# A change to a kernel

A Trainium2 kernel in raw Bass. Each change is traced through the code before it is run; then its result is given, and at the end why.

## The inputs

From the reference program:

~~~python
kernel_name = 'mk_decoder_postln_d2_seqx_r8_653d2b'
~~~

The reference program's inputs, by name, type and shape:

~~~text
x: float32 [4, 256, 256]
ctx_512: float32 [4, 256, 64]
L0_attn_q_a_w: float32 [256, 192]
L0_attn_q_a_ln_w: float32 [192]
L0_attn_q_b_w: float32 [192, 6144]
L0_attn_kv_a_w: float32 [256, 128]
L0_attn_kv_a_ln_w: float32 [64]
L0_attn_kv_b_w: float32 [64, 8192]
L0_attn_o_w: float32 [4096, 256]
L0_xattn_Wq: float32 [64, 64]
L0_xattn_Wk: float32 [64, 64]
L0_xattn_gamma_raw: float32 []
L0_ffn_Wr: float32 [256, 7]
L0_ffn_br: float32 [7]
L0_ffn_gate_bias: float32 [7]
L0_ffn_Wup: float32 [7, 256, 256]
L0_ffn_bup: float32 [7, 256]
L0_ffn_Wgate: float32 [7, 256, 256]
L0_ffn_bgate: float32 [7, 256]
L0_ffn_Wdown: float32 [7, 256, 256]
L0_ffn_bdown: float32 [7, 256]
L0_ffn_Wsu: float32 [256, 256]
L0_ffn_bsu: float32 [256]
L0_ffn_Wsg: float32 [256, 256]
L0_ffn_bsg: float32 [256]
L0_ffn_Wsd: float32 [256, 256]
L0_ffn_bsd: float32 [256]
L1_attn_Wqkv: float32 [256, 768]
L1_attn_bqkv: float32 [768]
L1_attn_Wout: float32 [256, 256]
L1_attn_bout: float32 [256]
L1_xattn_W_k: float32 [64, 64]
L1_xattn_b_k: float32 [64]
L1_xattn_ln_gamma: float32 [256]
L1_xattn_ln_beta: float32 [256]
L1_ffn_w_gate: float32 [1024, 256]
L1_ffn_w_up: float32 [1024, 256]
L1_ffn_w_down: float32 [256, 1024]
~~~

## The kernel

This version passes the check below. Parts that the changes do not touch are left out, as marked.

~~~python
from collections import defaultdict, deque
from contextlib import ExitStack
from dataclasses import dataclass
import numpy as np
import concourse.bass as bass
from concourse import mybir
F32 = mybir.dt.float32
F32R = mybir.dt.float32r
U32 = mybir.dt.uint32
I32 = mybir.dt.int32
ALU = mybir.AluOpType
ACT = mybir.ActivationFunctionType
AX = mybir.AxisListType.X
P = 128
B, S, D = 4, 256, 256
T = B * S
NT = T // P
TB = S // P
DC = D // P
HALF = 512
NHALF = T // HALF
TH = HALF // P
CTX = 64
NH, QLR, KVLR, DR, DN, DV = 32, 192, 64, 64, 128, 128
QREST = QLR - P
DQK = DN + DR
GH = 4
NG = NH // GH
NEG = -1.0e30
Q0 = KVLR + DR
# ... lines 31 to 36 left out
HV1 = HD1 + 1
HK1 = 64
HEADS_PER_TILE = P // HK1
MAX1, LATE1, END1 = 3 * HD1, 3 * HD1 + 2, 3 * HD1 + 3
T1 = H1 // HEADS_PER_TILE
G1 = H1 // GH
N_PROBS, N_QT, N_QK1 = 8, 4, 5
F_LATE = 4
MASKED1 = -10000.0 * HD1 ** 0.5
BIAS_ROWS = (0, 32)
HID = 1024
HT = HID // P
MT = 2
NU = NHALF * HT // MT
# ... lines 51 to 61 left out
def plain(ap):
    return ap.bitcast(F32)
class Signal:
    def __init__(self, sem, keys):
        self.sem = sem
        self.at = {key: n + 1 for n, key in enumerate(keys)}
# ... lines 68 to 71 left out
        self.sem, self.n = sem, 0
# ... lines 73 to 82 left out
    def wait_ge(self, sem, value):
        if self.seen.get(id(sem), 0) < value:
            self.engine.wait_ge(sem, value)
            self.seen[id(sem)] = value
class Turns:
    def __init__(self):
        self.place, self.before, self.latest = {}, {}, {}
# ... lines 90 to 94 left out
class By:
    step: tuple
    engine: str
@dataclass(frozen=True)
class Hold:
    ring: str
    turn: tuple
    left: By
    places: tuple = None
class Plan:
# ... lines 105 to 111 left out
    def stage(self, step, parts, *needs, holds=(), ahead=0.0, items=1):
        self.parts[step], self.ahead[step], self.items[step] = [], ahead, items
        for part in parts.split(","):
            engine, us = part.split()
            engine, _, table = engine.partition(":")
            self.parts[step].append((engine, float(us), table))
        self.needs[step] = [n if isinstance(n, By) else By(n, self.LAST) for n in needs]
        self.holds[step] = list(holds)
    LAST = "last"
    def levels(self):
        after = defaultdict(list)
        missing = {step: len(needs) for step, needs in self.needs.items()}
        for step, needs in self.needs.items():
# ... lines 125 to 137 left out
        for step in reversed(sequence):
# ... lines 139 to 155 left out
    def arrange(self):
# ... lines 157 to 160 left out
        while waiting or running:
# ... lines 162 to 179 left out
            at, _, before = running.pop(step)
# ... lines 181 to 199 left out
def halves(h):
    return (2 * h, 2 * h + 1)
# ... lines 202 to 220 left out
def stages_before(n, i):
    before = unit_readers(n - 2)
    return before[i] if unit_parts(n) == 3 else sorted(set(sum(before, [])))
def make_plan():
    plan = Plan({"bank": range(8), "probs": range(N_PROBS), "probsT": range(6), "soft": range(14), "stat": range(5),
                 "rope": range(3), "qT": range(N_QT), "ctx": range(2), "u_pair": range(2),
                 "g_pair": range(2), "g1": range(2 + HT - F_LATE), "qk1": range(N_QK1), "top1": range(3), "rope1": range(1),
                 "ctx1": range(2)})
    stage = plan.stage
    def bank(*turn, left, places=None):
        return Hold("bank", turn, By(*left), places)
    for name, issue, move in (("low", 1.0, 0.9), ("xT0", 0.5, 1.4), ("xT1", 0.5, 1.4), ("const", 2.0, 0.9), ("identity", 0.5, 0.2), ("x", 0.5, 2.8),
                              ("ctx", 0.5, 0.7), ("xattn", 3.4, 0.4), ("attn1", 3.8, 2.2), ("router", 4.5, 0.4)):
        stage(("load", name), f"SP {issue}, DMA {move}, WAY 2", *[("zero",)] if name == "router" else [])
    stage(("zero",), "POOL 1.5")
    for n in range(N_UNITS):
        if n < 2:
            needs = []
        elif n - 2 < U_EXPERT:
            needs = [("w_q", n - 2), ("w_v", n - 2)]
        else:
            needs = [("split", n - 2, i) for i in range(unit_parts(n - 2))]
        stage(("load", n), "SP 3.6, DMA 3.8, WAY 2" if n < U_EXPERT else "SP 1.5, DMA 2.2, WAY 2", *needs)
        if n >= U_EXPERT:
            for i in range(unit_parts(n)):
                us = (0.63, 1.35) if unit_parts(n) == 3 else (1.5, 3.5)
                stage(("split", n, i), "ACT {}, POOL {}".format(*us), ("load", n), *stages_before(n, i))
    stage(("split", "router", 0), "ACT 0.2, POOL 0.3", ("load", "router"))
    stage(("consts",), "ACT 2.5, DVE 1.1", ("load", "attn1"), ("load", "identity"), ("zero",), By(("down_T", 1), "ACT"))
    for h in range(NHALF):
        stage(("down", h), "PE 4.5, ACT 3, DVE 2.4", ("load", f"xT{h}"), ("load", "low"),
              holds=[bank("low", t, left=(("down", h), "ACT" if t % 2 == 0 else "DVE")) for t in range(h * TH, (h + 1) * TH)]
              + [Hold("stat", ("down", h), By(("down_scale", h), "ACT"))], items=4)
        stage(("down_root", h), "DVE 2.7", ("down", h))
        stage(("down_rope", h), "POOL 2.5", ("down", h), ("load", "const"))
        stage(("down_scale", h), "POOL 1.3, ACT 1.5, DVE 0.9", ("down_root", h), ("load", "const"), items=4)
        stage(("down_T", h), "PE 1.9, ACT 1.8, DVE 1.4", ("down_scale", h), ("down_rope", h), ("load", "identity"),
              holds=[bank("qaT", h, c, left=(("down_T", h), "DVE")) for c in range(2)]
              + [bank("keyT", h, left=(("down_T", h), "ACT"))], items=3)
# ... lines 260 to 273 stand in the diff
                stage(("q_lat", n, g, p), "ACT 1.2", By(q, "PE"))
        for b in range(B):
            for half in range(2):
                heads = (2 * half, 2 * half + 1)
                stage(("s", b, g, half), "PE 1.31, DVE 1.22, ACT:exp 1.8", ("q", b // 2, g, half), ("q_lat", b // 2, g, half),
                      ("key_swap", b // 2), *[By(("s", b - 1, g, half), "PE")] if b % 2 else [],
                      holds=[bank("s", b, g, h, left=(("s", b, g, half), "DVE")) for h in heads]
                      + [Hold("probs", ("s", b, g, h), By(("pT", b, g, half), "PE")) for h in heads]
                      + [Hold("soft", (b, g, h), By(("norm", b, g, half), "POOL")) for h in heads], items=2)
                stage(("norm", b, g, half), "DVE 0.3, POOL 1.65", ("s", b, g, half), items=2)
                stage(("pT", b, g, half), "PE 0.66, ACT 0.8", ("norm", b, g, half),
                      holds=[bank("pT", b, g, h, left=(("pT", b, g, half), "ACT")) for h in heads]
                      + [Hold("probsT", (b, g, h), By(("pv", b, g), "PE")) for h in heads], items=2)
# ... lines 287 to 308 left out
    def stat(step, reader, engine="ACT"):
        return Hold("stat", step, By(reader, engine))
    def transposed(tag, b, last, *needs):
        step = ("xT", tag, b)
# ... lines 313 to 402 left out
    for h in range(NHALF):
        for m in range(HT):
# ... lines 405 to 408 left out
            stage(("f_split", h, m), "ACT 0.55, DVE 0.75", ("f_up", h, m),
                  holds=[Hold("g1", (h, m), By(("f_down", h, m), "PE"), (0, 1)) if (h, m) < (NHALF - 1, F_LATE) else
                         Hold("g1", (h, m), By(("f_end", NHALF - 1), "PE"), (2 + m - F_LATE,))])
            if (h, m) < (NHALF - 1, F_LATE):
                stage(("f_down", h, m), "PE 1.42", ("f_split", h, m), ("split", u, 2), *[("f_down", h, m - 1)] if m else [],
                      holds=[bank("f_down", h, i, left=(("out_stats", b), "DVE")) for i, b in enumerate(halves(h)) if m == 0])
# ... lines 415 to 417 left out
              ("f_down", NHALF - 1, F_LATE - 1), *[By(("f_end", i - 1), "PE")] if i else [])
    for b in range(B):
        stage(("out_stats", b), "DVE 1.9, POOL 2.0", ("f_end", b % 2) if b // 2 == NHALF - 1 else ("f_down", 0, HT - 1),
              holds=[stat(("out_stats", b), ("out_norm", b), "DVE")])
        stage(("out_norm", b), "DVE 0.65, SP 0.5", ("out_stats", b))
    return plan.arrange()
NORM_AFTER = {"att_stats": "att_norm", "att_mix": "mix_norm", "exp_stats": "exp_norm", "bi_stats": "bi_norm",
              "sim_mix": "ffn_norm"}
PLAN = make_plan()
ORDER = PLAN.order
def build(nc, a, out_dram):
    with ExitStack() as ctx:
        write_program(nc, ctx, a, out_dram)
def write_program(nc, ctx, a, out_dram):
    def room(side="left"):
        stack = ctx.enter_context(ExitStack())
        def sb(name, shape, dt=F32):
            return stack.enter_context(nc.sbuf_tensor(name, shape, dt, side=side))
        return stack, sb
    def several(sb, name, n, shape, dt=F32):
# ... lines 438 to 443 left out
    _, sb = room()
    ident = sb("identity", [P, P])
    iota = sb("iota", [P, NE])
    x = sb("x", [P, NT, D])
    y = sb("y", [P, NT, D])
    xT = sb("xT_plain", [P, DC, T])
    xT_pair = pair(sb, "xT", [P, DC, T])
    qaT = xT_pair
    ctxT = sb("ctxT", [CTX, T])
    kv_tok = sb("kv_tok", [P, NT, CTX])
# ... lines 454 to 460 stand in the diff
    w_router = pair(sb, "w_router", [P, DC, NE])
    w_router_in = sb("w_router_in", [P, DC, NE])
    router_rows = sb("router_rows", [P, 2, NE])
    b_down = sb("b_down", [NE, D])
# ... lines 465 to 469 left out
    probs_e = sb("probs_e", [P, NT, NE])
# ... lines 471 to 473 left out
    bias1 = sb("bias1", [P, 4 * D], F32R)
    ones1 = sb("ones1", [P, P], F32R)
# ... lines 476 to 480 left out
    heads0, sb = room()
# ... lines 482 to 488 left out
    keyT = several(sb0, "keyT", 2, [P, T])
    qk_x = sb0("qk_x", [CTX, 2, T])
    sim_buf = several(sb0, "sim", 2, [P, 3, S])
    best = several(sb0, "best", 2, [P, 8])
    w_qk_x = sb0("w_qk_x", [CTX, 2, CTX])
    w_kv_x = sb0("w_kv_x", [CTX, CTX])
    kv_bias_col = sb0("kv_bias_col", [CTX, 1])
    kv_bias_row = sb0("kv_bias_row", [P, CTX])
    start, sb = room()
    w_down0 = sb("w_down0", [P, DC, KVLR + DR + QLR])
    rope0 = sb("rope0", [P, TB, 2, DR])
    q_ln = sb("q_ln", [P, 2])
    kv_ln = sb("kv_ln", [P, KVLR])
    low = sb("low", [P, NT, Q0 + QLR + QREST])
    sums = sb("sums", [P, NHALF, 2, TH])
    start.close()
    qT = several(sb0, "qT", N_QT, [P, 2, HALF])
    rope_buf2 = sb0("rope_buf2", [P, 2, HALF])
    front0.close()
    moe, sb = room("right")
    u_pair = pairs(sb, "u_pair", 2, [P, DC, HALF])
    g_pair = pairs(sb, "g_pair", 2, [P, DC, HALF])
    heads0.close()
    _, sb = room()
# ... lines 513 to 523 left out
    _, sb = room("right")
# ... lines 525 to 544 left out
    def signal(name, keys):
        names.append(name)
        return Signal(ctx.enter_context(nc.semaphore(name)), list(keys))
# ... lines 548 to 559 left out
        return signal.sem, max(signal.at[k] for k in keys)
    tiles_of = {h: range(h * TH, (h + 1) * TH) for h in range(NHALF)}
    keys = keys_in_order_of("PE")
    low_ready = signal("low_ready", [t for h, in keys("down") for t in tiles_of[h]])
# ... lines 564 to 600 left out
    lowT_hi = signal("lowT_hi", keys("down_T", (0, 1, "key")))
# ... lines 602 to 604 left out
    q_lat = signal("q_lat", keys("q_lat"))
# ... lines 606 to 640 left out
    qaT_lo = signal("qaT_lo", keys("down_T", range(2)))
# ... lines 642 to 677 left out
    keys = keys_in_order_of("POOL")
    key_rot = signal("key_rot", [h for h, in keys("down_rope")])
    q_twice = signal("q_twice", [t for h, in keys("down_scale") for t in tiles_of[h]])
    rot_lo = signal("rot_lo", keys("w_q"))
    q_rot = signal("q_rot", keys("q"))
    normed = signal("normed", heads(keys, "norm"))
    newton = signal("newton", [s for s in ORDER["POOL"] if s in seeded.at])
    zeroed = signal("zeroed", [s[0] for s in ORDER["POOL"] if s[0] in ("zero", "rows1", "late_rows1")])
    gated = signal("gated", keys("e_gate", range(DC)))
    qk_roped = signal("qk_roped", keys("qkv"))
    qk_lo = signal("qk_lo", keys("qk_split", "qk"))
    split_lo = signal("split_lo", keys("split"))
    own_dve, own_pool = (ctx.enter_context(nc.semaphore(n)) for n in ("own_dve", "own_pool"))
    names += ["own_dve", "own_pool"]
    def dma_semaphore(name):
        names.append(name)
        return ctx.enter_context(nc.semaphore(name))
    loaded = {n: dma_semaphore(f"loaded_{n}") for n in
              ("xT0", "xT1", "low", "const", "identity", "x", "ctx", "xattn", "attn1", "router")}
    raw_loaded = [[dma_semaphore(f"raw{i}_{part}") for part in "ab"] for i in range(2)]
    key_swapped = [dma_semaphore(f"key_swapped{h}") for h in range(NHALF)]
    q_swapped_at = [dma_semaphore(f"q_swapped{i}") for i in range(N_QT)]
    top_landed_at = [dma_semaphore(f"top_landed{i}") for i in range(3)]
    stored = [dma_semaphore(f"stored{b}") for b in range(B)]
    N_LOADS = {"xT0": 1, "xT1": 1, "low": 2, "const": 5, "identity": 1, "x": 1, "ctx": 1, "xattn": 6, "attn1": 9, "router": 10}
    def landed(name):
        return loaded[name], 16 * N_LOADS[name]
    def top_landed(b, g):
        place = top1_turns.place[b, g]
        rank = [k for k in keys_in_order_of("SP")("top_T") if top1_turns.place[k] == place].index((b, g))
        return top_landed_at[place], 16 * 2 * HEADS_PER_TILE * (rank + 1)
    def q_swapped(n, g, p):
        place = qT_turns.place[n, g, p]
        rank = [k for k in keys_in_order_of("SP")("q") if qT_turns.place[k] == place].index((n, g, p))
        return q_swapped_at[place], 16 * len(SWAPS) * (rank + 1)
    def qT_free(n, g, p):
        before = qT_turns.before[n, g, p]
        if before is None:
            return []
        n, g, p = before
        return [latest(scored, [(b, g, 2 * p + j) for b in halves(n) for j in range(2)])]
    UNIT_LOADS = [(5, 2)] * NG + [(3, 0)] * NE + [(1, 0)] + [(3, 0)] * NU
    def raw_landed(n, part=0):
# ... lines 721 to 727 stand in the diff
                o.rearrange("p (h n) -> p h n", h=GH))
    N_Q = 2 * GH * P
    SWAPS = [(at + i * DR // 2, at + (1 - i) * DR // 2) for at in (0, DR) for i in range(2)]
    def turned_rows(j):
        return (slice(KVLR, P), slice(0, KVLR)) if j == 0 else (slice(0, DR), slice(DR, P))
# ... lines 733 to 774 left out
    def cols(b):
        return slice(b * S, (b + 1) * S)
# ... lines 777 to 801 left out
    def bank_of(turn):
        return bank[banks.place[turn]]
    def bank_free(turn):
        before = banks.before[turn]
        return [] if before is None else [bank_left(before)]
    def probs_free(turn):
        before = in_probs.before[turn]
# ... lines 809 to 816 left out
    def probsT_free(turn):
        before = in_probsT.before[turn]
# ... lines 819 to 821 left out
    def qk1_free(b, g):
        before = qk1_turns.before[b, g]
        return [] if before is None else [latest(st1_ready, [(before[0], GH * before[1] + h) for h in range(GH)])]
    def soft_free(turn):
        before = in_soft.before[turn]
# ... lines 827 to 843 left out
    def free(turns, turn, signal, tail=()):
        before = turns.before[turn]
# ... lines 846 to 852 left out
    def tensor_program(t):
        w = Waits(t)
        def mm(out, lhsT, rhs, start=True, stop=True, shared=False):
            return t.matmul(out, lhsT, rhs, start=start, stop=stop, skip_group_check=shared)
# ... lines 857 to 864 left out
        def transpose(out, in_):
            rows = in_.shape[0]
            return t.transpose(out, in_, ident[0:rows, 0:rows])
        def wait_bank(turn):
            for s in bank_free(turn):
                w.wait_ge(*s)
            return bank_of(turn)
        for step in ORDER["PE"]:
            name, *k = step
            if name == "down":
                h, = k
                for tile in tiles_of[h]:
                    w.wait_ge(*landed(f"xT{h}"))
                    w.wait_ge(*landed("low"))
                    out = wait_bank(("low", tile))[:, 0:Q0 + QLR]
                    mm(out, xT[:, 0, tile * P:(tile + 1) * P], w_down0[:, 0, :], True, False)
                    mm(out, xT[:, 1, tile * P:(tile + 1) * P], w_down0[:, 1, :], False, True).then_inc(low_ready.sem, 1)
            elif name == "down_T":
                h, = k
                w.wait_ge(*landed("identity"))
                for c in range(2):
                    out = wait_bank(("qaT", h, c))
                    for i, tile in enumerate(tiles_of[h]):
                        w.wait_ge(*q_scaled[tile])
                        w.wait_ge(*q_twice[tile])
                        ins = transpose(out[:, i * P:(i + 1) * P], low[:, tile, Q0 + c * P:Q0 + (c + 1) * P])
# ... lines 891 to 893 left out
                for i, tile in enumerate(tiles_of[h]):
# ... lines 895 to 897 left out
            elif name == "w_q":
                g, = k
                nope, k_lat, _, _, _ = group_raw(g)
# ... lines 901 to 909 stand in the diff
                _, _, _, v_lat, o = group_raw(g)
                w.wait_ge(*raw_landed(g, 1))
                out = wait_bank(("vo", g))
                for i in range(GH):
                    ins = mm(out[i % 2 * KVLR:(i % 2 + 1) * KVLR, i // 2 * D:(i // 2 + 1) * D],
                             v_lat[:, i, :], o[:, i, :], shared=True)
                ins.then_inc(vo_ready.sem, 1)
            elif name == "q":
                n, g, p = k
                w_q = group_q(g)
# ... lines 920 to 927 stand in the diff
                    first, rest = (w_q[:, c, kind, 2 * p:2 * p + 2, :] for c in range(2))
                    mm3(out, first, qaT[:, 0, at], True, False)
                    mm(out, rest.hi, qaT.hi[:, 1, at], False, False)
                    mm(out, rest.hi, qaT.lo[:, 1, at], False, True).then_inc(q_ready.sem, 1)
            elif name == "s":
# ... lines 933 to 939 left out
                for j in range(2):
# ... lines 941 to 943 left out
                    mm(out[:, S:S + P], q[:, j, at:at + P], keys_b[:, 0:P]).then_inc(scored.sem, 1)
# ... lines 945 to 953 left out
            elif name == "pv":
# ... lines 955 to 958 left out
                for h in range(GH):
# ... lines 960 to 963 left out
                    mm(out[:, P:S], key_tok[:, t1, 0:KVLR], p[:, S:S + P], False, True, True).then_inc(pv_ready.sem, 1)
# ... lines 965 to 974 left out
            elif name == "adj_qk":
                i, = k
                w.wait_ge(*landed("xattn"))
                w.wait_ge(*landed("ctx"))
                for h in range(NHALF):
                    out = wait_bank(("adj_qk", i, h))[0:CTX, :]
                    mm(out, w_qk_x[:, i, :], ctxT[:, h * HALF:(h + 1) * HALF]).then_inc(adj_qk_ready.sem, 1)
            elif name == "adj_sim":
# ... lines 983 to 985 left out
                for i, tile in enumerate(batch_tiles(b)):
                    out = wait_bank(("adj_sim", b, i))[:, 0:S]
                    mm(out, qk_x[:, 0, tile * P:(tile + 1) * P], qk_x[:, 1, cols(b)]).then_inc(sim_ready.sem, 1)
# ... lines 989 to 997 left out
            elif name == "ctx_tok":
                w.wait_ge(*landed("xattn"))
                w.wait_ge(*landed("ctx"))
# ... lines 1001 to 1004 left out
            elif name == "ctx_T":
                for h in range(NHALF):
                    out = wait_bank(("ctx_T", h))[0:CTX, :]
                    mm(out, w_kv_x[:, :], ctxT[:, h * HALF:(h + 1) * HALF]).then_inc(ctx_T_ready.sem, 1)
            elif name == "xT":
# ... lines 1010 to 1012 left out
                out = wait_bank(("xT", tag, b))
# ... lines 1014 to 1017 left out
            elif name == "route_lin":
                h, = k
                w.wait_ge(*split_lo["router", 0])
                w.wait_ge(*latest(xT_lo, [("experts", b) for b in halves(h)]))
# ... lines 1022 to 1057 left out
            elif name == "e_down":
# ... lines 1059 to 1062 left out
                if e == E_ROUTED:
                    w.wait_ge(*route_T_copied[h,])
                    w.wait_ge(*landed("router"))
# ... lines 1066 to 1073 left out
            elif name == "qkv":
# ... lines 1075 to 1077 left out
                w.wait_ge(*xT_lo["attn1", b])
# ... lines 1079 to 1084 left out
            elif name == "v1":
# ... lines 1086 to 1088 left out
                w.wait_ge(*xT_lo["attn1", b])
# ... lines 1090 to 1167 left out
            elif name == "out1":
                b, = k
                w.wait_ge(*ctx1_T_copied[b,])
                w.wait_ge(*landed("attn1"))
# ... lines 1172 to 1195 left out
            elif name == "f_up":
                h, m = k
                u, at, rows = h * (HT // MT) + m // MT, slice(h * HALF, (h + 1) * HALF), slice(m % MT * P, (m % MT + 1) * P)
                w_gu, _ = ffn_w(u)
# ... lines 1200 to 1207 left out
            elif name == "f_down":
                h, m = k
                u = h * (HT // MT) + m // MT
                _, w_dn = ffn_w(u)
# ... lines 1212 to 1232 left out
    def scalar_program(s):
# ... lines 1234 to 1245 left out
        for step in ORDER["ACT"]:
            name, *k = step
            if name == "down":
                h, = k
                for tile in tiles_of[h][::2]:
                    src = bank_of(("low", tile))
                    w.wait_ge(*low_ready[tile])
                    copy(low[:, tile, 0:Q0 + QLR], src[:, 0:Q0 + QLR]).then_inc(low_even.sem, 1)
# ... lines 1254 to 1268 left out
            elif name == "down_T":
                h, = k
                at = slice(h * HALF, (h + 1) * HALF)
                w.wait_ge(*landed("const"))
# ... lines 1273 to 1277 left out
            elif name == "consts":
                bias_in = y[:, 0:4, :].rearrange("p t d -> p (t d)")
                w.wait_ge(*landed("attn1"))
                w.wait_ge(*landed("identity"))
                w.wait_ge(*zeroed["zero"])
# ... lines 1283 to 1287 left out
            elif name == "w_q":
                g, = k
                _, _, rot, _, _ = group_raw(g)
                w_q = group_q(g)
# ... lines 1292 to 1294 left out
                copy(w_q.hi[:, :, 1, :, :], rot).then_inc(rot_hi.sem, 1)
                w.wait_ge(*absorbed[g,])
                out = bank_of(("absorb", g))[:, :].rearrange("p (c h d) -> p c h d", c=2, h=GH)
                copy(w_q.hi[:, :, 0, :, :], out).then_inc(abs_hi.sem, 1)
            elif name == "w_v":
# ... lines 1300 to 1303 left out
                copy(group_out(g).hi, bank_of(("vo", g))[:, :].rearrange("p (j n) -> p j n", n=D)).then_inc(vo_hi.sem, 1)
# ... lines 1305 to 1338 left out
            elif name == "adj_gate":
                w.wait_ge(*landed("xattn"))
# ... lines 1341 to 1361 left out
            elif name == "xT":
# ... lines 1363 to 1367 left out
                copy(dst[:, :, cols(b)],
                     bank_of(("xT", tag, b))[:, :].rearrange("p (c s) -> p c s", s=S)).then_inc(xT_hi.sem, 1)
            elif name == "split":
                unit, i = k
                if unit == "router":
                    w.wait_ge(*landed("router"))
# ... lines 1374 to 1455 left out
            elif name == "top_T":
                b, g = k
                w.wait_ge(*topT_ready[b, g])
                if top1_turns.before[b, g] is not None:
                    w.wait_ge(*top_landed(*top1_turns.before[b, g]))
# ... lines 1461 to 1525 left out
    def vector_program(v):
        w, own = Waits(v), Own(own_dve)
# ... lines 1528 to 1552 left out
        def statistics(step, tiles, eps=LN_EPS):
            place = in_stat.place[step]
            before = in_stat.before[step]
            if before is not None and before[0] in NORM_AFTER:
                last = halves(before[1])[-1] if before[0] == "exp_stats" else before[1]
                w.wait_ge(*x_normed[NORM_AFTER[before[0]], last])
            elif before is not None and before in seeded.at:
                w.wait_ge(*newton[before])
# ... lines 1561 to 1578 left out
        for step in ORDER["DVE"]:
            name, *k = step
            if name == "down":
                h, = k
                for tile in tiles_of[h][1::2]:
                    w.wait_ge(*low_ready[tile])
                    v.tensor_copy(low[:, tile, 0:Q0 + QLR],
                                  bank_of(("low", tile))[:, 0:Q0 + QLR]).then_inc(low_odd.sem, 1)
# ... lines 1587 to 1602 left out
            elif name == "down_scale":
# ... lines 1604 to 1606 left out
                w.wait_ge(*landed("const"))
# ... lines 1608 to 1610 left out
            elif name == "down_T":
                h, = k
                at = slice(h * HALF, (h + 1) * HALF)
                w.wait_ge(*zeroed["zero"])
                for c in range(2):
                    n = (P, QREST)[c]
                    w.wait_ge(*lowT_hi[h, c])
                    stt(qaT.lo[0:n, c, at], bank_of(("qaT", h, c))[0:n, :], q_ln[0:n, c:c + 1],
                        plain(qaT.hi[0:n, c, at]), ALU.mult, ALU.subtract).then_inc(qaT_lo.sem, 1)
# ... lines 1620 to 1624 left out
            elif name == "w_q":
                g, = k
                _, _, rot, _, _ = group_raw(g)
                w_q = group_q(g)
                w.wait_ge(*rot_hi[g,])
                twice = w_q.hi[QREST:, 1, 1, :, :]
                tt(twice, rot[QREST:, 1, :, :], plain(twice), ALU.subtract).then_inc(rot_rest.sem, 1)
                out = bank_of(("absorb", g))[:, :].rearrange("p (c h d) -> p c h d", c=2, h=GH)
                w.wait_ge(*abs_hi[g,])
                tt(w_q.lo[:, 0, 0, :, :], out[:, 0, :, :], plain(w_q.hi[:, 0, 0, :, :]), ALU.subtract)
                twice = w_q.hi[QREST:, 1, 0, :, :]
                tt(twice, out[QREST:, 1, :, :], plain(twice), ALU.subtract).then_inc(abs_rest.sem, 1)
            elif name == "w_v":
                g, = k
                w_out = group_out(g)
                w.wait_ge(*vo_hi[g,])
                tt(w_out.lo, bank_of(("vo", g))[:, :].rearrange("p (j n) -> p j n", n=D), plain(w_out.hi),
                   ALU.subtract).then_inc(vo_lo.sem, 1)
            elif name == "q":
                n, g, p = k
                rp = rope_buf[rope_turns.place[n, g, p]]
                src = bank_of(("q", n, g, p, "rot"))[:, :].rearrange("p (b s) -> p b s", s=S)
                w.wait_ge(*q_ready[n, g, p, "rot"])
                for left in free(rope_turns, (n, g, p), q_rot):
                    w.wait_ge(*left)
                for kind, done in ((1, rope_sin), (0, rope_cos)):
                    tt(rp[:, kind, :].rearrange("p (b s) -> p b s", s=S), src,
                       rope0_T[:, kind, :].unsqueeze(1).to_broadcast([P, HALF // S, S]), ALU.mult).then_inc(done.sem, 1)
# ... lines 1653 to 1675 left out
            elif name == "out":
                b, g = k
                w.wait_ge(*out_ready[b, g])
                w.wait_ge(*landed("x"))
# ... lines 1680 to 1720 left out
            elif name == "ctx_tok":
                w.wait_ge(*ctx_tok_ready[0])
                w.wait_ge(*landed("xattn"))
                tt(kv_tok[:, :, :], bank_of(("ctx_tok",))[:, :].rearrange("p (t d) -> p t d", d=CTX),
                   kv_bias_row[:, :].unsqueeze(1).to_broadcast([P, NT, CTX]), ALU.add).then_inc(kv_tok_done.sem, 1)
            elif name == "xT":
                tag, b = k
                if tag != "bilinear":
                    w.wait_ge(*xT_hi[tag, b])
                    tt(xT_pair.lo[:, :, cols(b)], bank_of(("xT", tag, b))[:, :].rearrange("p (c s) -> p c s", s=S),
                       plain(xT_pair.hi[:, :, cols(b)]), ALU.subtract).then_inc(xT_lo.sem, 1)
# ... lines 1732 to 1744 left out
            elif name == "route_gate":
# ... lines 1746 to 1750 left out
                w.wait_ge(*landed("router"))
# ... lines 1752 to 1771 left out
            elif name == "route_soft":
                h, = k
                rt, st = router_buf[h], rt_stat[h]
                gate, _, pick, tmp = (rt[:, i, :, :] for i in range(4))
# ... lines 1776 to 1826 left out
            elif name == "qkv":
# ... lines 1828 to 1832 left out
                w.wait_ge(*landed("attn1"))
# ... lines 1834 to 1886 left out
            elif name == "sim_stats":
                b, = k
                w.wait_ge(*bi_sim_ready[b,])
                w.wait_ge(*landed("attn1"))
# ... lines 1891 to 1921 left out
            elif name == "f_split":
# ... lines 1923 to 1925 left out
                tt(gp.lo[:, :], probs[in_probs.place["f_up", h, m]][:, :], plain(gp.hi[:, :]), ALU.subtract).then_inc(f_g_lo.sem, 1)
# ... lines 1927 to 1940 left out
    def pool_program(g_):
        w, own = Waits(g_), Own(own_pool)
# ... lines 1943 to 1946 left out
        def reciprocal_root(step):
            place, n = in_stat.place[step], len(tiles_of[0]) if step[0] == "exp_stats" else TB
            ve, r, s_ = (stat[place][:, j, 0:n] for j in range(3))
            w.wait_ge(*zeroed["zero"])
# ... lines 1951 to 1975 left out
        def done(step):
# ... lines 1977 to 1979 left out
            return {
                "zero": lambda: zeroed[name], "rows1": lambda: zeroed[name], "late_rows1": lambda: zeroed[name],
                "down_rope": lambda: key_rot[k[0]], "down_scale": lambda: q_twice[tiles_of[k[0]][-1]],
                "w_q": lambda: rot_lo[tuple(k)], "q": lambda: q_rot[tuple(k)],
# ... lines 1984 to 1986 left out
        step = None
        for next_step in ORDER["POOL"]:
            before, step = step, next_step
            name, *k = step
            if before is not None and "q" in (name, before[0]):
                w.wait_ge(*done(before))
            if name == "zero":
                own(g_.memset(plain(qaT.lo[:, 1, :]), 0.0))
                own(g_.memset(plain(bias1[:, :]), 0.0))
                own(g_.memset(plain(ones1[:, :]), 1.0))
                own(g_.memset(power[:, :], -0.5))
                own(g_.memset(w_router_in[:, :, :], 0.0))
                g_.memset(router_rows[:, :, :], 0.0).then_inc(zeroed.sem, 1)
            elif name == "down_rope":
                h, = k
                tiles = tiles_of[h]
                for tile in tiles:
                    w.wait_ge(*(low_odd if tile % 2 else low_even)[tile])
                w.wait_ge(*landed("const"))
                at, hd = slice(tiles[0], tiles[0] + TH), DR // 2
                rot = low[:, at, KVLR:Q0].rearrange("p (b t) d -> p b t d", t=TB)
# ... lines 2008 to 2023 left out
            elif name == "w_q":
                g, = k
                _, _, rot, _, _ = group_raw(g)
                w_q = group_q(g)
                w.wait_ge(*rot_hi[g,])
                tt(w_q.lo[:, 0, 1, :, :], rot[:, 0, :, :], plain(w_q.hi[:, 0, 1, :, :]), ALU.subtract).then_inc(rot_lo.sem, 1)
# ... lines 2030 to 2046 left out
            elif name == "split":
                unit, i = k
                w.wait_ge(*split_hi[unit, i])
                if unit == "router":
                    tt(w_router.lo[:, :, :], w_router_in[:, :, :], plain(w_router.hi[:, :, :]), ALU.subtract).then_inc(split_lo.sem, 1)
                else:
# ... lines 2053 to 2055 left out
                    tt(dst.lo, src, plain(dst.hi), ALU.subtract).then_inc(split_lo.sem, 1)
# ... lines 2057 to 2063 left out
            elif name == "rows1":
# ... lines 2065 to 2075 left out
                g_.memset(plain(k_rows[:, 1, :, LATE1:END1]), 1.0).then_inc(zeroed.sem, 1)
# ... lines 2077 to 2099 left out
    def sync_program(q):
        w = Waits(q)
        def load(name, pairs):
            for dst, src in pairs:
                q.dma_start(dst, src).then_inc(loaded[name], 16)
        def load_unit(n):
            part_a, part_b = raw_loaded[n % 2]
            if n < U_EXPERT:
                nope, k_lat, rot, v_lat, o = group_raw(n)
                h = slice(n * GH, (n + 1) * GH)
                q.dma_start(nope, a["w_nopeT"][:, h, :]).then_inc(part_a, 16)
                q.dma_start(k_lat, a["w_k_latT"][:, h, :]).then_inc(part_a, 16)
                q.dma_start(rot[:, 0, :, :], a["w_rot"][0:P, h, :]).then_inc(part_a, 16)
                for at in (0, QREST):
                    q.dma_start(rot[at:at + QREST, 1, :, :], a["w_rot"][P:QLR, h, :]).then_inc(part_a, 16)
                q.dma_start(v_lat, a["w_v_latT"][:, h, :]).then_inc(part_b, 16)
                q.dma_start(o, a["w_o"][:, h, :]).then_inc(part_b, 16)
            elif n < U_QKV:
# ... lines 2118 to 2121 left out
                for i, src in enumerate(srcs):
# ... lines 2123 to 2125 left out
            else:
                gu, dn = ffn_view(w_raw[n % 2])
                m = (n - U_FFN) % (HT // MT) * MT
                for i, weight in enumerate(("w_gateT", "w_upT")):
                    q.dma_start(gu[:, i, :, :], a[weight].rearrange("(c p) n -> p c n", p=P)[:, :, m * P:(m + MT) * P]
                                ).then_inc(part_a, 16)
                q.dma_start(dn, a["w_downT"].rearrange("(m p) n -> p m n", p=P)[:, m:m + MT, :]).then_inc(part_a, 16)
        small = {
            "xT0": [(xT[:, :, 0:HALF], a["xT"].rearrange("(c p) t -> p c t", p=P)[:, :, 0:HALF])],
            "xT1": [(xT[:, :, HALF:], a["xT"].rearrange("(c p) t -> p c t", p=P)[:, :, HALF:])],
            "low": [(w_down0[:, :, Q0:], a["L0_attn_q_a_w"].rearrange("(c p) n -> p c n", p=P)),
                    (w_down0[:, :, 0:Q0], a["L0_attn_kv_a_w"].rearrange("(c p) n -> p c n", p=P))],
            "const": [(mask0[:, :], a["mask0"]), (rope0[:, :, :, :], a["rope0"]), (rope0_T[:, :, :], a["rope0_T"]), (q_ln[:, :], a["q_ln"]),
                      (kv_ln[:, :], a["L0_attn_kv_a_ln_w"].partition_broadcast(P))],
            "identity": [(ident[:, :], a["identity"])],
            "x": [(x[:, :, :], a["x"].rearrange("b (t p) d -> p (b t) d", p=P))],
            "ctx": [(ctxT[:, :], a["ctxT"])],
            "xattn": [(w_qk_x[:, 0, :], a["L0_xattn_WqT"]), (w_qk_x[:, 1, :], a["L0_xattn_WkT"]),
# ... lines 2144 to 2146 left out
            "attn1": [(y[row:row + 1, lo_:hi_, :], a[name].rearrange("(o t d) -> o t d", o=1, d=D))
# ... lines 2148 to 2160 left out
        for name, *k in ORDER["SP"]:
            if name == "load":
                n, = k
                if n in small:
                    if n == "router":
                        w.wait_ge(*zeroed["zero"])
# ... lines 2167 to 2174 left out
            elif name == "key_swap":
# ... lines 2176 to 2178 left out
                q.dma_start(keyT[1][0:DR, at], keyT[0][KVLR:, at]).then_inc(key_swapped[h], 16)
                q.dma_start(keyT[1][DR:, at], keyT[0][0:KVLR, at]).then_inc(key_swapped[h], 16)
            elif name == "q":
# ... lines 2182 to 2186 left out
                for src, dst in SWAPS:
                    j = 0 if src >= KVLR else 1
                    q.dma_start(qT[place][dst:dst + DR // 2, j, :],
                                rope_buf[rope_turns.place[n, g, p]][src:src + DR // 2, 1, :]).then_inc(q_swapped_at[place], 16)
            elif name == "top_T":
# ... lines 2192 to 2194 left out
                for c in range(2):
                    for j in range(HEADS_PER_TILE):
                        row = HK1 * j + MAX1 + c
                        q.dma_start(plain(qT1[n][row:row + 1, j::2, :]),
                                    plain(topT[place][c * GH + j:(c + 1) * GH:2, :])).then_inc(top_landed_at[place], 16)
# ... lines 2200 to 2217 left out
def constants():
# ... lines 2219 to 2225 left out
    return {
        "identity": np.eye(P, dtype=np.float32),
        "mask0": mask0.astype(np.float32),
        "mask1": mask1.astype(np.float32),
        "rope0": by_tile(rope_table(S, DR)),
        "rope0_T": np.tile(np.stack([cos, -sin], 0).transpose(2, 0, 1), (2, 1, 1)),
        "rope1": by_tile(rope_table(S, HD1)),
        "iota": np.broadcast_to(np.arange(NE, dtype=np.float32), (P, NE)).copy(),
    }
def layouts(w):
    q_b = w["L0_attn_q_b_w"].reshape(QLR, NH, DQK)
    kv_b = w["L0_attn_kv_b_w"].reshape(KVLR, NH, DN + DV)
    out = {
# ... lines 2239 to 2245 stand in the diff
        "w_o": w["L0_attn_o_w"].reshape(NH, DV, D).transpose(1, 0, 2),
        "q_ln": np.stack([w["L0_attn_q_a_ln_w"][0:P], np.tile(w["L0_attn_q_a_ln_w"][P:QLR], 2)], 1),
        "L0_xattn_WqT": w["L0_xattn_Wq"].T,
        "L0_xattn_WkT": w["L0_xattn_Wk"].T,
        "gamma_raw": w["L0_xattn_gamma_raw"].reshape(1),
        "L1_xattn_WkT": w["L1_xattn_W_k"].T,
        "L1_b_col": w["L1_xattn_b_k"].reshape(CTX, 1),
        "bsd_row": w["L0_ffn_bsd"].reshape(1, D),
        "bup_cols": w["L0_ffn_bup"].reshape(E_ROUTED, DC, P).transpose(2, 0, 1),
        "bsu_cols": w["L0_ffn_bsu"].reshape(DC, P).T,
# ... lines 2256 to 2280 left out
~~~

## The check

Each version is built for the chip and then run in the instruction-level simulator with its race detector on. The run must end, and the outputs must be finite and agree with the reference within bounds. A version can fail by a data race, a semaphore race, a deadlock, NaN or inf, wrong values, a read of memory that it has not written, or a refusal by the build. The simulator fills memory that was never written with NaN and refuses most reads of bytes that still belong to an earlier tile. The race detector takes semaphore waits and drains, with what follows from them, as order. Queue order serves between TensorE's matmuls and transposes, except in the row-tile case below; on another engine it does not order a compute instruction's write after an earlier compute instruction's read, whatever the distance. It also counts as data races, when nothing orders them, two engines on one PSUM bank and 32-partition quadrant, reads included; two matmuls from different row tiles of one tiling mode into one bank and quadrant; and two Pool instructions in which different Q7 cores both read or both write the same 16 partitions, the cores being counted from each operand's start partition. A wait on an engine's compute instruction covers its earlier compute instructions. Most reads of SBUF or PSUM bytes last written under another tensor's name are refused, padding included.

## Change 1, to the kernel above

~~~diff
--- before.py
+++ after.py
@@ -260,14 +260,14 @@
         stage(("key_swap", h), "SP 1.2, DMA 0.8, WAY 2", By(("down_T", h), "ACT"))
     for g in range(NG):
         before = [] if g < 2 else [s for part in unit_readers(g - 2) for s in part]
-        stage(("w_q", g), "PE 2.4, ACT 1.3, DVE 1.3, POOL 0.8", ("load", g), *before,
+        stage(("w_q", g), "PE 1.7, ACT 1.3, DVE 1.3, POOL 0.8", ("load", g), *before,
               holds=[bank("absorb", g, left=(("w_q", g), "DVE"))])
         stage(("w_v", g), "PE 1, ACT 0.6, DVE 0.6", ("load", g), *before,
               holds=[bank("vo", g, left=(("w_v", g), "DVE"))])
         for n in range(NHALF):
             for p in range(GH // 2):
                 q = ("q", n, g, p)
-                stage(q, "PE 2.35, DVE 1.4, SP 2.2, DMA 0.8, WAY 2, POOL 2.7", ("w_q", g), ("down_T", 0), ("down_T", 1), ("zero",),
+                stage(q, "PE 2.35, DVE 1.4, SP 2.2, DMA 0.8, WAY 2, POOL 2.7", ("w_q", g), ("down_T", n), By(("down", 1), "PE"), ("zero",),
                       holds=[bank(*q, "rot", left=(q, "DVE")), bank(*q, "lat", left=(("q_lat", n, g, p), "ACT")),
                              Hold("rope", (n, g, p), By(q, "POOL")), Hold("qT", (n, g, p), By(("s", halves(n)[-1], g, p), "PE"))],
                       items=2)
@@ -454,7 +454,7 @@
     kvT = sb("kvT", [CTX, T])
     probs = several(sb, "probs", N_PROBS, [P, 2 * S])
     soft = several(sb, "soft", 14, [P, 3, 2])
-    RAW, SPLIT = GH * (QLR + 2 * KVLR + D) + 2 * GH * DR, 3 * DC * D
+    RAW, SPLIT = GH * (2 * P + 2 * KVLR + D) + 2 * GH * DR, 3 * DC * D
     w_raw = several(sb, "w_raw", 2, [P, RAW])
     w_split = pairs(sb, "w_split", 2, [P, SPLIT])
     gate_col = sb("gate_col", [P, 4])
@@ -721,7 +721,7 @@
         return raw_loaded[n % 2][part], 16 * sum(UNIT_LOADS[m][part] for m in range(n % 2, n + 1, 2))
     def group_raw(g):
         t = w_raw[g % 2]
-        cuts = np.cumsum([0, GH * QLR, GH * KVLR, 2 * GH * DR, GH * KVLR, GH * D])
+        cuts = np.cumsum([0, GH * 2 * P, GH * KVLR, 2 * GH * DR, GH * KVLR, GH * D])
         nope, k_lat, rot, v_lat, o = (t[:, int(m):int(n)] for m, n in zip(cuts[:-1], cuts[1:]))
         return (nope.rearrange("p (h q) -> p h q", h=GH), k_lat.rearrange("p (h d) -> p h d", h=GH),
                 rot.rearrange("p (c h d) -> p c h d", c=2, h=GH), v_lat.rearrange("p (h d) -> p h d", h=GH),
@@ -901,9 +901,8 @@
                 w.wait_ge(*raw_landed(g, 0))
                 out = wait_bank(("absorb", g))[:, :].rearrange("p (c h d) -> p c h d", c=2, h=GH)
                 for i in range(GH):
-                    mm(out[:, 0, i, :], nope[:, i, 0:P], k_lat[:, i, :])
-                    for at in (0, QREST):
-                        ins = mm(out[at:at + QREST, 1, i, :], nope[:, i, P:], k_lat[:, i, :], shared=True)
+                    for c in range(2):
+                        ins = mm(out[:, c, i, :], nope[:, i, c * P:(c + 1) * P], k_lat[:, i, :])
                 ins.then_inc(absorbed.sem, 1)
             elif name == "w_v":
                 g, = k
@@ -920,8 +919,7 @@
                 w.wait_ge(*rot_lo[g,])
                 w.wait_ge(*rot_rest[g,])
                 w.wait_ge(*abs_rest[g,])
-                for h in range(NHALF):
-                    w.wait_ge(*qaT_lo[h, 1])
+                w.wait_ge(*qaT_lo[n, 1])
                 at = slice(n * HALF, (n + 1) * HALF)
                 for kind in (1, 0):
                     out = wait_bank(("q", n, g, p, ("lat", "rot")[kind]))[:, :]
@@ -2239,7 +2237,7 @@
         "x": w["x"],
         "xT": w["x"].reshape(T, D).T,
         "ctxT": w["ctx_512"].reshape(T, CTX).T,
-        "w_nopeT": q_b[:, :, :DN].transpose(2, 1, 0),
+        "w_nopeT": np.concatenate([q_b, q_b[P:]])[:, :, :DN].transpose(2, 1, 0),
         "w_rot": q_b[:, :, DN:].reshape(QLR, NH // 2, 2, DR)[:, :, ::-1, :].reshape(QLR, NH, DR),
         "w_k_latT": kv_b[:, :, :DN].transpose(2, 1, 0),
         "w_v_latT": kv_b[:, :, DN:].transpose(2, 1, 0),
~~~

### Trace

1. The diff, hunk by hunk.
 - Plan: `w_q` PE estimate drops from 2.4 to 1.7. Each `q` stage swaps the need `("down_T", 0), ("down_T", 1)` for `("down_T", n), By(("down", 1), "PE")`.
 - `RAW`: the nope part of `w_raw` grows from `GH * QLR` to `GH * 2 * P`.
 - `group_raw`: the first cut moves to match.
 - PE `w_q`: two full 128-row matmuls per head replace one full matmul and two 64-row ones, in the bank `absorb`.
 - PE `q`: the waits on `qaT_lo[0, 1]` and `qaT_lo[1, 1]` become one on `qaT_lo[n, 1]`.
 - `layouts`: `w_nopeT` gets 64 repeated rows of `q_b`.

2. Shapes of the new weight layout. `q_b` is (192, 32, 192). `np.concatenate([q_b, q_b[P:]])` adds rows 128 to 191 again, giving 256 rows. After `[:, :, :DN].transpose(2, 1, 0)` the shape is (128, 32, 256). The load `q.dma_start(nope, a["w_nopeT"][:, h, :])` moves (128, 4, 256) into a view of 4 * 256 = 1024 floats, cut as `GH * 2 * P`. `RAW` becomes 4 * (256 + 128 + 256) + 512 = 3072 floats, and the cuts sum to 1024 + 256 + 512 + 256 + 1024 = 3072. They agree. The load is still one DMA, so `UNIT_LOADS` (5, 2) stands: nope, k_lat, rot c=0, two rot halves, then two in part b.

3. Space: two raw buffers grow by 256 floats each, 2048 bytes per partition in all. Other allocations are left out, so no total can be formed; the growth is small.

4. The matmuls of `w_q`. For c=0 the stationary operand is `nope[:, i, 0:128]`, and for c=1 `nope[:, i, 128:256]`. The output `out[:, c, i, :]` is 128 partitions by 64 columns. The old code put latent rows 128 to 191 at partitions 0 to 63 and again at 64 to 127; the new layout holds those same rows twice along the stationary columns, so the result is identical. Does a `start=True` matmul spoil a neighbour? By the Trainium skill's PSUM page, `first_mm` clears bits and not data over the bank and the quadrants written. Each group here is a single matmul with start and stop, so nothing is accumulated later and no value is lost. Eight matmuls per group, with the last `ins` carrying `absorbed`: PE completes matmuls in program order, so the increment covers all of them.

5. Readers of `absorb`: `copy(w_q.hi[:, :, 0, :, :], out)` and the two DVE subtractions use the same (c, h, d) view. The lower half of c=1 is compared with `w_q.hi[QREST:, 1, 0, :, :]` as before. This hunk is sound.

6. The wait hunk: what does `q` with n read? `at = slice(n * HALF, ...)`, `qaT.hi[:, :, at]` and `qaT.lo[:, :, at]`. DVE writes `qaT.lo` for c=0 and then c=1 of half h, each after `lowT_hi[h, c]`. So `qaT_lo[n, 1]` covers every qaT byte that `q` reads. As an input dependency the narrower wait is enough.

7. What else did the removed wait protect? The allocation order matters here. `start, sb = room()` holds `w_down0`, `rope0`, `q_ln`, `kv_ln`, `low` and `sums`; then come `start.close()` and `qT = several(sb0, "qT", N_QT, [P, 2, HALF])`. So `qT` is laid over the room `start`.
 - `start` in bytes per partition: `w_down0` 2*320*4 = 2560, at 0. `rope0` 2*2*64*4 = 1024, at 2560. `q_ln` 8, at 3584. `kv_ln` 256, at 3592. `low` 8*384*4 = 12288, at 3848. `sums` 64, at 16136. The end is 16200 before any padding.
 - `qT[0]` covers 0 to 4096, `qT[1]` 4096 to 8192, `qT[2]` 8192 to 12288 and `qT[3]` 12288 to 16384.
 - So `qT[0]` lies on all of `w_down0`, `rope0`, `q_ln` and `kv_ln`. Tiles 4 to 7 of `low` begin at 3848 + 4*1536 = 9992, under `qT[2]` and `qT[3]`.

8. Who reads those bytes for half 1? `down_rope 1` on Pool works on `low`, with `const` (which carries `rope0`) landed. `down_T 1` on PE transposes `low[:, tile, Q0 + c * P:...]` for tiles 4 to 7. `down_T 1` on DVE runs `stt(qaT.lo[0:n, c, at], ..., q_ln[0:n, c:c + 1], ...)`. The added need `By(("down", 1), "PE")` covers only the reads of `w_down0`. It does not cover `q_ln` or `low`.

9. Who writes `qT` in `q`? SP issues `q.dma_start(qT[place][dst:dst + DR // 2, j, :], rope_buf[...])`, and the `q_lat` stage on ACT follows the lat bank. The waits at lines 2182 to 2186 and in the ACT body are left out. The printed `qT_free(n, g, p)` returns an empty list on the first turn of a place, because `before` is None. It guards `qT` against earlier `qT` turns and not against the room `start`.

10. Could the new order still place `down_T 1` safely ahead? Old chain: every q matmul waited on `qaT_lo[1, 1]`, the last DVE instruction of `down_T 1`, which follows its `Q0 + c * P` transposes and their `lowT_hi`. Every reader of half 1's `low` and `q_ln` thus preceded every `qT` write. New chain for (0, 0, 0): PE waits on `qaT_lo[0, 1]`, `rot_lo[0]`, `rot_rest[0]` and `abs_rest[0]`. Only if DVE's `w_q 0` stands after `down_T 1` would `abs_rest[0]` cover the reads.

11. Rough timing from the stage figures. SP issues low 1.0, xT0 0.5, xT1 0.5, const 2.0, identity 0.5 and unit 0 3.6, about 8.1 in all, so unit 0 lands near 14 if it is issued next. PE spends 4.5 on each `down`, starting near 5, so `down 1` ends near 14 to 15. `w_q 0` then runs through PE, ACT, DVE and Pool by about 20. `down_T 0` ends near 20 as well, with `down_T 1` some 4 to 5 later, since `down_root` (2.7) and `down_scale` come between. So DVE's `w_q 0` probably comes before `down_T 1`, and `q (0, 0, 0)` overlaps it. `levels` and `arrange` are partly left out, so the exact sequence is not proved.

12. Consequence with that order: the first `qT` turn, probably place 0, has its swapped rows written by DMA and its latent rows by ACT with no wait reaching back to DVE's `stt` of `down_T 1`. That instruction reads `q_ln` at byte 3584, which is column 384 of `qT[0][:, 1, :]`. Places 2 and 3 meet the transposes of `low` in the same way. Even where ACT places its own `down_T 1` before `q_lat`, nothing orders ACT's write after the DVE read. If the write came fully first, the read would find bytes last written under the name qT, which is refused, but an unordered pair is the likelier first report.

13. Other places: `keyT` and `qk_x` are allocated before `start` and do not share its bytes. `rope_buf2` begins at 16384, beyond `start`. Semaphore counts are unchanged, and the plan's needs remain acyclic.

14. Weighing: the weight repacking is sound, and qaT inputs are covered by `qaT_lo[n, 1]`. The removed wait on the other half also guarded the reuse of the `start` room by `qT`, and its replacement covers only `w_down0`. The forecast is a data race between a first `qT` write for n=0 and half 1's reads of `q_ln` or `low`. A stale-name read is the next most likely form. A pass would need the plan to have put `w_q 0` after `down_T 1` on DVE.

Verdict before the run: it fails with a data race (chance of passing: 13 in 100).

### Result

The version failed with a data race.

~~~text
RaceCondition: Single-core race (core 0)
WRITE(qT0) without proper synchronization with prior op READ(q_ln) which is DVE instruction #62, but this WRITE is only synchronized with DVE instructions through #60.
Prior Instruction I-7759 : DVE TensorScalarPtr wait:S[lowT_hi]>=4 out=[dt.float32r@xT_lo_set+512:[[2048, 128], [1, 512]]] in=[dt.float32@bank7_set:[[512, 128], [1, 512]], dt.float32@q_ln_set:[[2, 128], [1, 1]], dt.float32@xT_hi_set+512:[[2048, 128], [1, 512]]] op0=AluOpType.mult reverse0=False op1=AluOpType.subtract reverse1=False apply_transpose=False is_tensor_scalar_addr=False is_scalar_tensor_tensor=True is_tensor_tensor_scan=False negate_second_output=False  update:S[qaT_lo]++1
Current Instruction I-5652 : ACT Activation out=[dt.float32@qT0_set+66048:[[1024, 64], [1, 512]]] in=[dt.float32@bank4_set+32768:[[512, 64], [1, 512]], 0, 1, 0] func=ActivationFunctionType.Copy  update:S[q_lat]++1
~~~

## Trying a fix

Step 12 found this: ACT I-5652 writes `qT0` from partition 64 (offset 66048), synchronized through DVE #60 only, while I-7759 (#62), the `stt` of `down_T 1` with c=0, still reads `q_ln`. First turns in `qT_free` need `qaT_lo[NHALF - 1, 1]`.

~~~diff
--- before.py
+++ after.py
@@ -268,9 +268,9 @@
             for p in range(GH // 2):
                 q = ("q", n, g, p)
-                stage(q, "PE 2.35, DVE 1.4, SP 2.2, DMA 0.8, WAY 2, POOL 2.7", ("w_q", g), ("down_T", n), By(("down", 1), "PE"), ("zero",),
+                stage(q, "PE 2.35, DVE 1.4, SP 2.2, DMA 0.8, WAY 2, POOL 2.7", ("w_q", g), ("down_T", n), By(("down_T", 1), "PE"), ("zero",),
                       holds=[bank(*q, "rot", left=(q, "DVE")), bank(*q, "lat", left=(("q_lat", n, g, p), "ACT")),
                              Hold("rope", (n, g, p), By(q, "POOL")), Hold("qT", (n, g, p), By(("s", halves(n)[-1], g, p), "PE"))],
                       items=2)
-                stage(("q_lat", n, g, p), "ACT 1.2", By(q, "PE"))
+                stage(("q_lat", n, g, p), "ACT 1.2", By(q, "PE"), ("down_T", 1))
         for b in range(B):
             for half in range(2):
@@ -714,5 +714,5 @@
         before = qT_turns.before[n, g, p]
         if before is None:
-            return []
+            return [qaT_lo[NHALF - 1, 1]]
         n, g, p = before
         return [latest(scored, [(b, g, 2 * p + j) for b in halves(n) for j in range(2)])]
~~~

The wait on `qaT_lo[NHALF - 1, 1]` follows both `stt` reads of `q_ln` and, through `lowT_hi`, half 1's transposes. The needs on `down_T 1` keep ACT and PE from reaching `q` work ahead of what feeds that wait. No bytes or counts change. ACT and SP likely take `qT_free` in their left-out lines. A deadlock from SP's wait, or a fault of the new order, remains possible but less likely than a pass. Chance of passing: 79 in 100.

The patched version passed the check.

The run confirms that this pair is ordered, and shows no deadlock; it was not run on a chip. The patch cures the fault. That ACT and SP call `qT_free` was a guess at left-out lines, and the pass does not settle it, since the new plan may order the pair through a bank wait. The try says too much of half 1's transposes: through `lowT_hi[1, 1]` the wait follows the `Q0` transposes, while the key transposes come after those in PE's `down_T`. They are covered because PE's `down_T` 1 is now planned ahead of its `q` matmuls, whose results the writers await. The patch gives up part of the overlap: PE's `q` work is planned behind its `down_T` 1, and `q_lat` behind the whole of `down_T` 1. Place 1, bytes 4096 to 8192, holds only half 0 tiles of `low`, so its wait is likely spare. No run tested the three edits singly.

## Why change 1 failed

The rule, from the message: a write must be ordered after another engine's earlier read of the same bytes, whatever name they had. Before the change, PE's wait on `qaT_lo[1, 1]` in front of every `q` matmul gave that order, since ACT and SP act on `q` results.

A chip can be harmed: the Trainium skill's big-picture page says engines run independently and unsynchronized access to one memory is a real hazard. An early write would replace the scale `q_ln`.

The trace in hindsight. The forecast was right. Steps 7 to 9 decided it. Step 14 has a false sentence: "A pass would need the plan to have put `w_q 0` after `down_T 1` on DVE". `wait_bank(("q", ...))` could also cover the read, since a `qaT` bank is left by DVE's `down_T`. Step 10 leaves that wait out of its list of PE waits, though what it says of `abs_rest[0]` alone is true. Step 11 rested on estimated times and the left-out arrangement; the result settles that the DVE read was not covered. The second danger in step 12, half 1 tiles of `low` under places 2 and 3, is not shown by the message; in the patched version the wait that `qT_free` returns for a first turn orders the `Q0` transposes too, wherever the writers call it, and the key transposes stand ahead of the `q` matmuls on PE.

To carry over. When a wait is narrowed to the inputs an instruction reads, lay out in bytes any closed room that its outputs, or those of the steps behind it, reuse, and check that every last reader there is still awaited.
